# A change to a kernel

A Trainium2 kernel in Tile for eight cores. Each change is traced through the code before it is run; then its result is given, and at the end why.

## The inputs

From the reference program:

~~~python
kernel_name = 'mk_early_fusion_d1_tok_img1024_r4_b0065a'
~~~

The reference program's inputs, by name, type and shape, before any split over the cores:

~~~text
x: bfloat16 [16, 3, 112, 112]
txt: bfloat16 [16, 32, 256]
L0_tok_Wp: bfloat16 [768, 256]
L0_tok_bp: bfloat16 [256]
L0_tok_ln1_g: bfloat16 [768]
L0_tok_ln1_b: bfloat16 [768]
L0_tok_ln2_g: bfloat16 [256]
L0_tok_ln2_b: bfloat16 [256]
L0_attn_qkv_w: bfloat16 [3072, 256]
L0_attn_out_w: bfloat16 [256, 1024]
L0_attn_bias_p: bfloat16 [16, 1, 1]
L0_attn_bias_a: bfloat16 [16, 1, 1]
L0_attn_rope_freqs: bfloat16 [32]
L0_ffn_w_gate: bfloat16 [768, 256]
L0_ffn_w_up: bfloat16 [768, 256]
L0_ffn_w_down: bfloat16 [256, 768]
~~~

## The kernel

This version passes the check below.

~~~python
import math
from concourse import mybir, bass
BF = mybir.dt.bfloat16
F32 = mybir.dt.float32
I16 = mybir.dt.int16
U16 = mybir.dt.uint16
I32 = mybir.dt.int32
ALU = mybir.AluOpType
ACTF = mybir.ActivationFunctionType
AX = mybir.AxisListType
ET = mybir.EngineType
EIGHT = ("core_a", "core_b", "hbm")
GROUPS = [list(range(8))]
EPS = 1e-5
def input_shard_spec():
    return {
        "x": (EIGHT, None, None, None),
        "txt": (EIGHT, None, None),
        "L0_attn_qkv_w": (EIGHT, None),
        "L0_attn_out_w": (EIGHT, None),
        "L0_ffn_w_gate": (EIGHT, None),
        "L0_ffn_w_up": (EIGHT, None),
        "L0_ffn_w_down": (EIGHT, None),
    }
def raw(ap, dims, off=0):
    return bass.AP(ap.tensor, ap.offset + off, dims)
def bc(ap, axis, n):
    dims = [list(d) for d in ap.ap]
    dims.insert(axis, [0, n])
    return raw(ap, dims)
def kernel(tc, ins, outs):
    nc = tc.nc
    V, S, P, T = nc.vector, nc.scalar, nc.gpsimd, nc.tensor
    out = outs[0]
    with tc.sbuf_pool(name="sb", bufs=1) as sb, tc.psum_pool(name="ps", bufs=1) as ps, \
            tc.manual_schedule(engines={ET.PE, ET.Activation, ET.DVE, ET.Pool}):
        def st(shape, dt, name):
            return sb.tile(shape, dt, name=name)
        def pt(bank, shape, dt, name):
            return ps.tile(shape, dt, name=name, tag=f"b{bank}", bufs=1)
        def gather(dst, src):
            with tc.collective(replica_groups=GROUPS, shared_outs=[dst], sems=1) as cc:
                inc = cc.remote_dma_broadcast_einops(dst, src, remote_sem=cc.sems[0], repeat="R p f -> S p R f")
                cc.wait_inc(cc.sems[0], inc, acquire=[dst])
        idb = st([128, 128], BF, "idb")
        V.memset(idb[:], 0.0)
        P.affine_select(out=idb[:], in_=idb[:], compare_op=ALU.not_equal, fill=1.0, base=0,
                        pattern=[[-1, 128]], channel_multiplier=1)
        one = st([128, 256], BF, "one")
        V.memset(one[:], 1.0)
        xnat = st([42, 1792], BF, "xnat")
        nc.sync.dma_start(out=xnat[:], in_=ins["x"].rearrange("b c (hi ph) w -> (b c hi) (ph w)", ph=16))
        wqn = st([128, 3, 256], BF, "wqn")
        S.dma_start(out=wqn[:], in_=ins["L0_attn_qkv_w"].rearrange("(j p) d -> p j d", p=128))
        wp = st([128, 2, 3, 256], BF, "wp")
        nc.sync.dma_start(out=wp[:], in_=raw(ins["L0_tok_Wp"][:, :], [[768, 128], [384 * 256, 2], [1, 768]]))
        gb1 = st([128, 2, 2, 3], BF, "gb1")
        for i, nm in enumerate(["L0_tok_ln1_g", "L0_tok_ln1_b"]):
            P.dma_start(out=gb1[:, i], in_=raw(ins[nm][:], [[3, 128], [384, 2], [1, 3]]))
        frq = st([128, 1], BF, "frq")
        P.dma_start(out=frq[:], in_=raw(ins["L0_attn_rope_freqs"][:], [[0, 4], [1, 32], [1, 1]]))
        pab = st([81, 2, 16], BF, "pab")
        for i, nm in enumerate(["L0_attn_bias_p", "L0_attn_bias_a"]):
            nc.sync.dma_start(out=pab[:, i], in_=raw(ins[nm].rearrange("h a b -> (h a b)"), [[0, 81], [1, 16]]))
        bp = st([1, 256], BF, "bp")
        nc.sync.dma_start(out=bp[:], in_=ins["L0_tok_bp"][:].rearrange("(a d) -> a d", a=1))
        rows = st([98, 2, 256], BF, "rows")
        for i, nm in enumerate(["L0_tok_ln2_g", "L0_tok_ln2_b"]):
            nc.sync.dma_start(out=rows[:, i], in_=raw(ins[nm][:], [[0, 98], [1, 256]]))
        txt = st([64, 256], BF, "txt")
        nc.sync.dma_start(out=txt[:], in_=ins["txt"].rearrange("b s d -> (b s) d"))
        won = st([32, 1024], BF, "won")
        nc.sync.dma_start(out=won[:], in_=ins["L0_attn_out_w"][:, :])
        wgu = st([96, 2, 256], BF, "wgu")
        nc.sync.dma_start(out=wgu[:, 0], in_=ins["L0_ffn_w_gate"][:, :])
        nc.sync.dma_start(out=wgu[:, 1], in_=ins["L0_ffn_w_up"][:, :])
        wdn = st([128, 192], BF, "wdn")
        nc.sync.dma_start(out=wdn[:], in_=ins["L0_ffn_w_down"].rearrange("r (c i) -> (r c) i", c=4))
        pos = st([128, 81], F32, "pos")
        P.iota(pos[:], pattern=[[1, 81]], base=0, channel_multiplier=0, allow_small_or_imprecise_dtypes=True)
        dist = st([81, 81], F32, "dist")
        P.iota(dist[:], pattern=[[1, 81]], base=0, channel_multiplier=-1, allow_small_or_imprecise_dtypes=True)
        negsel = st([128, 4], F32, "negsel")
        V.memset(negsel[:], 0.0)
        kb8 = st([128, 16, 81], BF, "kb8")
        rlo = [st([128, 256], BF, f"rlo{i}") for i in range(2)]
        rhi = [st([128, 256], BF, f"rhi{i}") for i in range(2)]
        for i in range(2):
            P.memset(rhi[i][64:128].bitcast(F32), 0.0)
            P.memset(rlo[i][:].bitcast(F32), 0.0)
        P.memset(kb8[64:128], 0.0)
        for i in range(2):
            nc.sync.dma_start(out=rhi[i][49:81], in_=ins["txt"][i])
        wqs = [st([128, 384], BF, f"wqs{k}") for k in range(2)]
        wq = [st([128, 8, 384], BF, f"wq{k}") for k in range(2)]
        def enter(dsts):
            blk = tc.collective(replica_groups=GROUPS, shared_outs=dsts, sems=len(dsts))
            return blk, blk.__enter__()
        def send(cc, k, dst, src):
            return cc.remote_dma_broadcast_einops(dst, src, remote_sem=cc.sems[k], repeat="R p f -> S p R f")
        cw, ccw = enter([wq[0][:], wq[1][:]])
        epst = st([128, 1], F32, "epst")
        tiny = st([128, 1], BF, "tiny")
        mvf = st([81, 2, 2], F32, "mvf")
        mz = [st([128, 4, 81], BF, f"mz{u}") for u in range(2)]
        mx = [st([81, 4, 32], BF, f"mx{u}") for u in range(2)]
        idf = st([128, 128], F32, "idf")
        onef = st([4, 128], F32, "onef")
        mxx = st([128, 2], F32, "mxx")
        V.memset(epst[:], EPS)
        mhalf = st([128, 1], F32, "mhalf")
        V.memset(mhalf[:], -0.5)
        V.memset(tiny[:], 1.0 / 1024)
        V.memset(onef[:], 1.0)
        V.memset(mxx[:], 32767e-12)
        S.preload_act_table_set("trig_and_small")
        def ln_rstd(out_, var):
            S.activation(out_, var, ACTF.Ln, bias=epst[0:var.shape[0]])
            S.activation(out_, out_, ACTF.Exp, scale=-0.5)
        def pow_rstd(out_, var):
            V.tensor_scalar(out=var, in0=var, scalar1=EPS, scalar2=None, op0=ALU.add)
            P.tensor_tensor(out=out_, in0=var, in1=mhalf[0:var.shape[0]], op=ALU.pow)
        def warm(n, bank=7):
            wm = pt(bank, [128, 256], F32, "wm")
            for i in range(n):
                T.matmul(wm[:], lhsT=one[:, 0:128], rhs=one[:], start=True, stop=True)
        ch = [(h, c) for h in range(2) for c in range(3)]
        xr = [st([42, 7, 128], BF, f"xr{h}") for h in range(2)]
        ptx = [pt(2 + h, [128, 7, 42], BF, f"ptx{h}") for h in range(2)]
        ptr = [pt(k, [128, 384], BF, f"ptr{k}") for k in range(2)]
        xT = [st([128, 3, 98], BF, f"xT{h}") for h in range(2)]
        xsq = [st([128, 3, 98], BF, f"xsq{h}") for h in range(2)]
        xv = xnat[:].rearrange("p (h a w c) -> p h w a c", h=2, a=8, w=7)
        warm(12)
        V.tensor_copy(xr[0][:].rearrange("p w (a c) -> p w a c", a=8), xv[:, 0])
        S.copy(xr[1][:].rearrange("p w (a c) -> p w a c", a=8), xv[:, 1])
        for h in range(2):
            for w in range(7):
                T.transpose(ptx[h][:, w], xr[h][:, w], idb[0:42, 0:42])
            for j in range(3):
                T.transpose(ptr[h][:, j * 128:(j + 1) * 128], wqn[:, j, h * 128:(h + 1) * 128], idb[:])
        def xcopy(h, cp):
            for i in range(2):
                cp(xT[h][:, :, i * 49:(i + 1) * 49].rearrange("p c (q w) -> p c q w", q=7),
                   ptx[h][:].rearrange("p w (i c q) -> p i c q w", i=2, c=3)[:, i])
        def wcopy(k):
            S.copy(wqs[k][:].rearrange("p (n d h) -> p n d h", n=6, h=2), ptr[k][:].rearrange("p (n h d) -> p n d h", n=6, h=2))
        gf = st([128, 2, 3], F32, "gf")
        xg = [st([128, 3, 98], BF, f"xg{h}") for h in range(2)]
        V.scalar_tensor_tensor(out=dist[:], in0=dist[:], scalar=-1.0, in1=dist[:], op0=ALU.mult, op1=ALU.max)
        for u in range(2):
            V.memset(mx[u][:], 0.0)
        xcopy(0, V.tensor_copy)
        wcopy(0)
        xcopy(1, S.copy)
        wcopy(1)
        V.scalar_tensor_tensor(out=xsq[0][:], in0=xT[0][:], scalar=1024.0 / 768, in1=xT[0][:], op0=ALU.mult, op1=ALU.mult)
        S.activation(xsq[1][:], xT[1][:], ACTF.Square, scale=math.sqrt(1024.0 / 768))
        V.tensor_copy(gf[:], gb1[:, 0])
        for q, (h, c) in enumerate(ch):
            V.tensor_scalar(out=xg[h][:, c], in0=xT[h][:, c], scalar1=gf[:, h, c:c + 1], scalar2=None, op0=ALU.mult)
        warm(1)
        pc = pt(5, [98, 256], F32, "pc")
        for q, (h, c) in enumerate(ch):
            T.matmul(pc[:], lhsT=gb1[:, 0, h, c:c + 1].to_broadcast([128, 98]), rhs=wp[:, h, c], start=(q == 0), stop=(q == 5))
        pst = pt(4, [98, 2], F32, "pst")
        for q, (h, c) in enumerate(ch):
            T.matmul(pst[:, 0:1], lhsT=xT[h][:, c], rhs=one[:, 0:1], start=(q == 0), stop=(q == 5))
        for q, (h, c) in enumerate(ch):
            T.matmul(pst[:, 1:2], lhsT=xsq[h][:, c], rhs=tiny[:], start=(q == 0), stop=(q == 5))
        acc = pt(3, [98, 256], F32, "acc")
        for q, (h, c) in enumerate(ch):
            T.matmul(acc[:], lhsT=xg[h][:, c], rhs=wp[:, h, c], start=(q == 0), stop=(q == 5))
        pb = pt(6, [98, 256], F32, "pb")
        for q, (h, c) in enumerate(ch):
            T.matmul(pb[:], lhsT=gb1[:, 1, h, c:c + 1].to_broadcast([128, 98]), rhs=wp[:, h, c], start=(q == 0), stop=False)
        T.matmul(pb[:], lhsT=one[0:1, 0:98], rhs=bp[:], start=False, stop=True)
        colg = st([98, 256], F32, "colg")
        S.copy(colg[:], pc[:])
        wso = st([128, 256], BF, "wso")
        wo = st([128, 8, 256], BF, "wo")
        pwo = pt(2, [128, 256], BF, "pwo")
        wor = st([32, 1024], BF, "wor")
        S.copy(wor[:].rearrange("p (n d h) -> p n d h", n=16, h=2), won[:].rearrange("p (n h d) -> p n d h", n=16, h=2))
        for p in range(8):
            T.transpose(pwo[:, p * 32:(p + 1) * 32], wor[:, p * 128:(p + 1) * 128], idb[0:32, 0:32])
        S.copy(wso[:], pwo[:])
        incs = [send(ccw, k, wq[k][:], wqs[k][:]) for k in range(2)]
        pa = st([81, 2, 16], F32, "pa")
        pa8 = st([81, 16], F32, "pa8")
        for t in range(2):
            P.tensor_scalar(out=pa[:, t].rearrange("p (u j g) -> p u g j", u=2, j=4),
                            in0=pab[:, t].rearrange("p (u g j) -> p u g j", u=2, g=2), scalar1=0.01, scalar2=None, op0=ALU.max)
        P.tensor_scalar(out=pa8[:], in0=pa[:, 0], scalar1=-8.0, scalar2=None, op0=ALU.mult)
        for q in range(4):
            P.affine_select(out=negsel[:], in_=negsel[:], compare_op=ALU.not_equal, fill=-1.0, base=-32 * q, pattern=[[-1, 4]], channel_multiplier=1)
        kb = st([81, 16, 81], F32, "kb")
        def kb_mul(u):
            P.tensor_tensor(out=kb[:, u * 8:(u + 1) * 8], in0=bc(dist[:], 1, 8), in1=bc(pa[:, 1, u * 8:(u + 1) * 8], 2, 81), op=ALU.mult)
        def kb_ln(u):
            S.activation(kb[:, u * 8:(u + 1) * 8], kb[:, u * 8:(u + 1) * 8], ACTF.Ln, bias=1.0)
        def kb_scale(u):
            P.tensor_tensor(out=kb8[0:81, u * 8:(u + 1) * 8], in0=kb[:, u * 8:(u + 1) * 8], in1=bc(pa8[:, u * 8:(u + 1) * 8], 2, 81), op=ALU.mult)
        l1 = st([98, 4], F32, "l1")
        frf = st([128, 1], F32, "frf")
        ang = st([128, 81], F32, "ang")
        ki = st([128, 2, 81], I32, "ki")
        kf = st([128, 2, 81], F32, "kf")
        rd = st([128, 2, 81], F32, "rd")
        tabs = st([128, 2, 2, 81], BF, "tabs")
        b6B = st([64, 6], F32, "b6B")
        mvB = st([64, 2], F32, "mvB")
        xnB = st([64, 256], BF, "xnB")
        y = st([98, 256], F32, "y")
        a2 = bc(ang[:], 1, 2)
        V.tensor_copy(frf[:], frq[:])
        V.bn_stats(out=b6B[:], in_=txt[:])
        V.tensor_scalar(out=l1[:, 0:1], in0=pst[:, 0:1], scalar1=-1.0 / 768, scalar2=None, op0=ALU.mult)
        V.tensor_scalar(out=ang[:], in0=pos[:], scalar1=frf[:], scalar2=None, op0=ALU.mult)
        V.scalar_tensor_tensor(out=l1[:, 1:2], in0=l1[:, 0:1], scalar=l1[:, 0:1], in1=pst[:, 1:2], op0=ALU.mult, op1=ALU.subtract)
        V.tensor_scalar(out=ki[:, 0], in0=ang[:], scalar1=1.0 / (2 * math.pi), scalar2=0.25, op0=ALU.mult, op1=ALU.add)
        V.tensor_scalar(out=l1[:, 2:3], in0=l1[:, 1:2], scalar1=-1.0, scalar2=0.0, op0=ALU.mult, op1=ALU.max)
        V.tensor_scalar(out=ki[:, 1], in0=ang[:], scalar1=1.0 / (2 * math.pi), scalar2=0.0, op0=ALU.mult, op1=ALU.add)
        pow_rstd(l1[:, 3:4], l1[:, 2:3])
        V.tensor_copy(kf[:], ki[:])
        V.scalar_tensor_tensor(out=y[:], in0=colg[:], scalar=l1[:, 0:1], in1=acc[:], op0=ALU.mult, op1=ALU.add)
        V.scalar_tensor_tensor(out=rd[:], in0=kf[:], scalar=-6.28125, in1=a2, op0=ALU.mult, op1=ALU.add)
        V.scalar_tensor_tensor(out=y[:], in0=y[:], scalar=l1[:, 3:4], in1=pb[:], op0=ALU.mult, op1=ALU.add)
        V.scalar_tensor_tensor(out=rd[:], in0=kf[:], scalar=-(2 * math.pi - 6.28125), in1=rd[:], op0=ALU.mult, op1=ALU.add)
        b6 = st([98, 6], F32, "b6")
        mv2 = st([98, 2], F32, "mv2")
        V.bn_stats(out=b6[:], in_=y[:])
        V.tensor_scalar(out=rd[:, 0], in0=rd[:, 0], scalar1=0.5 * math.pi, scalar2=3.141592, op0=ALU.add, op1=ALU.min)
        V.bn_aggr(out=mv2[:], in_=b6[:])
        V.tensor_scalar(out=rd[:], in0=rd[:], scalar1=3.141592, scalar2=-3.141592, op0=ALU.min, op1=ALU.max)
        r2 = st([98, 2], F32, "r2")
        pow_rstd(r2[:, 0:1], mv2[:, 1:2])
        for i in range(2):
            S.activation(tabs[:, :, i], rd[:], ACTF.Sin)
        S.preload_act_table_set("natural_log_exp_and_others")
        V.scalar_tensor_tensor(out=y[:], in0=y[:], scalar=mv2[:, 0:1], in1=rows[:, 0], op0=ALU.subtract, op1=ALU.mult)
        kb_mul(0)
        V.bn_aggr(out=mvB[:], in_=b6B[:])
        pow_rstd(mvB[:, 1:2], mvB[:, 1:2])
        hA = st([98, 256], F32, "hA")
        V.scalar_tensor_tensor(out=hA[:], in0=y[:], scalar=r2[:, 0:1], in1=rows[:, 1], op0=ALU.mult, op1=ALU.add)
        mv3 = st([98, 2], F32, "mv3")
        b63 = st([98, 6], F32, "b63")
        V.bn_stats(out=b63[:], in_=hA[:])
        V.bn_aggr(out=mv3[:], in_=b63[:])
        ln_rstd(r2[:, 1:2], mv3[:, 1:2])
        xnA = st([98, 256], BF, "xnA")
        V.tensor_scalar(out=xnA[:], in0=hA[:], scalar1=mv3[:, 0:1], scalar2=r2[:, 1:2], op0=ALU.subtract, op1=ALU.mult)
        V.tensor_scalar(out=xnB[:], in0=txt[:], scalar1=mvB[:, 0:1], scalar2=mvB[:, 1:2], op0=ALU.subtract, op1=ALU.mult)
        kb_ln(0)
        hi = st([98, 256], BF, "hi")
        lo = st([98, 256], BF, "lo")
        S.copy(hi[:], hA[:])
        kb_mul(1)
        for k in range(2):
            ccw.wait_inc(ccw.sems[k], incs[k], acquire=[wq[k][:]])
        cw.__exit__(None, None, None)
        co_, cco = enter([wo[:]])
        inco = send(cco, 0, wo[:], wso[:])
        kb_scale(0)
        warm(21)
        def dequant_scales(src, nblk, n, name):
            sc = st([n, nblk], F32, name + "sc")
            inv = st([n, nblk], F32, name + "inv")
            V.tensor_reduce(out=sc[:], in_=src, axis=AX.X, op=ALU.max, apply_absolute_value=True)
            V.tensor_scalar(out=sc[:], in0=sc[:], scalar1=1.0 / 7.0, scalar2=1e-12, op0=ALU.mult, op1=ALU.max)
            V.reciprocal(out=inv[:], in_=sc[:])
            qi = st([n, nblk, 32], I16, name + "qi")
            return src, sc, inv, qi
        def dequant_q(src, sc, inv, qi):
            P.tensor_tensor(out=qi[:], in0=src, in1=bc(inv[:], 2, 32), op=ALU.mult)
            return sc, qi
        def dequant(nblk, n, name, sc, qi):
            dq = st([n, nblk, 32], BF, name + "dq")
            V.tensor_scalar(out=qi[:], in0=qi[:], scalar1=7.0, scalar2=-8.0, op0=ALU.min, op1=ALU.max)
            P.tensor_tensor(out=dq[:], in0=qi[:], in1=bc(sc[:], 2, 32), op=ALU.mult)
            return dq[:].rearrange("p b e -> p (b e)")
        xnT = st([128, 2, 2, 81], BF, "xnT")
        for nm, xn, n, o, w, bk in (("A", xnA, 98, 0, 49, 0), ("B", xnB, 64, 49, 32, 1)):
            px = pt(bk, [128, 2, 98], BF, "px" + nm)
            for k in range(2):
                T.transpose(px[:, k, 0:n], xn[:, k * 128:(k + 1) * 128], idb[0:n, 0:n])
            for k in range(2):
                V.tensor_copy(xnT[:, k, :, o:o + w], px[:, k, 0:n].rearrange("p (i t) -> p i t", i=2))
        dgs = dequant_scales(wgu[:].rearrange("p t (b e) -> p (t b) e", e=32), 16, 96, "dgu")
        for i in range(2):
            nc.sync.dma_start(out=rhi[i][0:49], in_=hi[i * 49:(i + 1) * 49])
        vv = st([81, 2, 16, 64], BF, "vv")
        OT = st([128, 8, 2, 81], BF, "OT")
        wqf = [w[:].rearrange("p r f -> p (r f)") for w in wq]
        wqx = [f.rearrange("p (n h) -> p n h", h=2) for f in wqf]
        qk = [st([128, 2, 2, 2, 2, 81], BF, f"qk{u}") for u in range(2)]
        rr = [st([128, 2, 2, 2, 2, 81], BF, f"rr{u}") for u in range(2)]
        ra = [st([128, 2, 2, 2, 2, 81], BF, f"ra{u}") for u in range(2)]
        rb = [st([128, 2, 2, 2, 2, 81], BF, f"rb{u}") for u in range(2)]
        ptl = [st([81, 4, 4, 81], BF, f"pt{u}") for u in range(2)]
        sbk = [None, None]
        tbk = [None, None]
        def project_qk(u):
            for t in range(2):
                for g in range(2):
                    pp = pt(u * 4 + t * 2 + g, [128, 2, 162], F32, "pp")
                    for h in range(2):
                        for k in range(2):
                            T.matmul(pp[:, h], lhsT=wqx[k][:, (t * 4 + u * 2 + g) * 128:(t * 4 + u * 2 + g + 1) * 128, h],
                                     rhs=xnT[:, k].rearrange("p i s -> p (i s)"), start=(k == 0), stop=(k == 1))
                    S.copy(qk[u][:, :, t, g].rearrange("p h i s -> p h (i s)"), pp[:])
        def project_v(u, imgs, banks):
            for i, b in zip(imgs, banks):
                pv = pt(b, [81, 512], F32, "pvp")
                for k in range(2):
                    T.matmul(pv[:], lhsT=xnT[:, k, i], rhs=wqf[k][:, 2048 + u * 512:2048 + (u + 1) * 512], start=(k == 0), stop=(k == 1))
                S.copy(vv[:, i, u * 8:(u + 1) * 8].rearrange("p h d -> p (h d)"), pv[:])
        def rope_mul(u, eng, dst, c, ts):
            for t in ts:
                tb = tabs[:, c].rearrange("p i s -> p (i s)")
                a, b, n = (dst[u][:, :, t], qk[u][:, :, t], 2) if t < 2 else (dst[u][:], qk[u][:], 4)
                f = "p h g i s -> p h g (i s)" if t < 2 else "p h t g i s -> p (h t) g (i s)"
                eng.tensor_tensor(out=a.rearrange(f), in0=b.rearrange(f), in1=bc(bc(tb, 1, 2), 1, n), op=ALU.mult)
        def rope_half(u, eng, dst, c, t, g):
            tb = tabs[:, c].rearrange("p i s -> p (i s)")
            f = "p h i s -> p h (i s)"
            eng.tensor_tensor(out=dst[u][:, :, t, g].rearrange(f), in0=qk[u][:, :, t, g].rearrange(f), in1=bc(tb, 1, 2), op=ALU.mult)
        def rope_add(u, ts, eng=(V, V)):
            for t in ts:
                x0, x1, y0, y1 = ((w[u][:, h, t] if t < 2 else w[u][:, h]) for w in (ra, rb) for h in range(2))
                r0, r1 = ((rr[u][:, h, t] if t < 2 else rr[u][:, h]) for h in range(2))
                eng[0].tensor_tensor(out=r0, in0=x0, in1=y1, op=ALU.subtract)
                eng[1].tensor_tensor(out=r1, in0=x1, in1=y0, op=ALU.add)
        def scores(u, lq, rq, banks, last, js=range(4)):
            for g in range(2):
                for i in range(2):
                    for h in range(2):
                        for j in js:
                            pr = slice(j * 32, (j + 1) * 32)
                            T.matmul(banks[j][:, g * 2 + i], lhsT=rr[u][pr, h, lq, g, i], rhs=rr[u][pr, h, rq, g, i],
                                     start=(g == 0 and i == 0 and h == 0), stop=False, skip_group_check=True)
            if last is not None:
                bias(u, banks, last, js)
        def bias(u, banks, last, js=range(4)):
            for j in js:
                T.matmul(banks[j][:], lhsT=idb[:, 0:81], rhs=bc(kb8[:, u * 8 + j * 2:u * 8 + j * 2 + 2], 2, 2),
                         start=False, stop=last, skip_group_check=True)
        def s_pass(u):
            sbk[u] = [pt(j, [81, 4, 81], F32, f"s{j}") for j in range(4)]
            scores(u, 0, 1, sbk[u], True)
        def row_max(u, js=range(4)):
            for j in js:
                V.tensor_reduce(out=mx[u][:, j, 0:4], in_=sbk[u][j][:], axis=AX.X, op=ALU.max)
        def neg_max_t(u, js, bank, spare=None, c=324):
            r = slice(32 * js[0], 32 * js[-1] + 32)
            if spare is None:
                pm = pt(bank, [128, 81], BF, "pm")[r]
            else:
                pm = spare[r, c:c + 42].bitcast(BF)[:, 0:81]
            T.transpose(pm, mx[u][:, js[0]:js[-1] + 1].rearrange("p j a -> p (j a)"), idb[0:81, 0:81])
            return pm
        def neg_max_m(u, js, pm):
            r = slice(32 * js[0], 32 * js[-1] + 32)
            V.tensor_tensor(out=mz[u][r], in0=bc(pm, 1, 4), in1=bc(negsel[r], 2, 81), op=ALU.mult)
        def t_pass(u, js=range(4)):
            if tbk[u] is None:
                tbk[u] = [None] * 4
            for j in js:
                tbk[u][j] = pt(j if u else 4 + j, [81, 4, 81], F32, f"t{j}")
            scores(u, 1, 0, tbk[u], None if u == 0 else False, js)
        def t_exp(u, js=range(4)):
            for j in js:
                r = slice(32 * j, 32 * j + 32)
                T.matmul(tbk[u][j][:], lhsT=one[r, 0:81], rhs=mz[u][r], start=False, stop=True, skip_group_check=True)
            for j in js:
                S.activation(ptl[u][:, j], tbk[u][j][:], ACTF.Exp, scale=0.125)
        lns = [[st([128, 4, 81], F32, f"lns{u}{i}") for i in range(2)] for u in range(2)]
        po = [[None] * 2, [None] * 2]
        pzs = [[None] * 2, [None] * 2]
        pot = [[None] * 2, [None] * 2]
        def warm_in(t, n):
            for i in range(n):
                T.matmul(t[:, 324:512], lhsT=one[:, 0:128], rhs=one[:, 0:188], start=True, stop=True)
        def pv_mm(u, i, jp):
            if jp == 0:
                if pot[u][i] is None:
                    pot[u][i] = pt(4 + i * 2, [128, 512], F32, "po")
                po[u][i] = pot[u][i][:, 0:324].rearrange("p (a s) -> p a s", a=4)
                pzs[u][i] = pt(5 + i * 2, [128, 4, 81], F32, "pz")
            for g in range(2):
                for e in range(2):
                    j = jp * 2 + e
                    pr = slice(e * 64, (e + 1) * 64)
                    T.matmul(pzs[u][i][pr, g * 2 + jp], lhsT=one[0:81, 0:64], rhs=ptl[u][:, j, g * 2 + i], start=True, stop=True)
                    T.matmul(po[u][i][pr, g * 2 + jp], lhsT=vv[:, i, u * 8 + g * 4 + j], rhs=ptl[u][:, j, g * 2 + i], start=True, stop=True)
        def pv_ln(u, jps=None):
            for f, sc_ in ((ACTF.Ln, 1.0), (ACTF.Exp, -1.0)):
                for i in range(2):
                    src = pzs[u][i] if f == ACTF.Ln else lns[u][i]
                    a, b = (x[:] if jps is None else x[:].rearrange("p (g j) s -> p g j s", j=2)[:, :, jps] for x in (lns[u][i], src))
                    S.activation(a, b, f, scale=sc_)
        def norm(u, i, jp=None):
            o, a, b = OT[:, u * 4:(u + 1) * 4, i], po[u][i], lns[u][i][:]
            if jp is not None:
                o, a, b = (x.rearrange("p (g j) s -> p g j s", j=2)[:, :, jp] for x in (o, a, b))
            V.tensor_tensor(out=o, in0=a, in1=b, op=ALU.mult)
        project_qk(0)
        project_qk(1)
        for t in range(2):
            rope_half(0, P, rb, 1, t, 0)
            rope_mul(0, V, ra, 0, [t])
            rope_half(0, V, rb, 1, t, 1)
            rope_add(0, [t])
        kb_ln(1)
        for t in range(2):
            rope_mul(1, P, rb, 1, [t])
        kb_scale(1)
        project_v(0, (0, 1), (4, 5))
        s_pass(0)
        t_pass(0)
        rope_mul(1, V, ra, 0, [2])
        row_max(0)
        pvt = [pt(i, [81, 512], F32, "pvp") for i in range(2)]
        for i in range(2):
            for k in range(2):
                T.matmul(pvt[i][:], lhsT=xnT[:, k, i], rhs=wqf[k][:, 2560:3072], start=(k == 0), stop=(k == 1))
                if i == 1 and k == 0:
                    pm0 = neg_max_t(0, range(4), 2)
            S.copy(vv[:, i, 8:16].rearrange("p h d -> p (h d)"), pvt[i][:])
        bias(0, tbk[0], False)
        rope_add(1, [0])
        neg_max_m(0, range(4), pm0)
        rope_add(1, [1], (P, V))
        dgq = dequant_q(*dgs)
        t_exp(0)
        s_pass(1)
        dns = dequant_scales(wdn[:].rearrange("p (b e) -> p b e", e=32), 6, 128, "ddn")
        V.tensor_tensor(out=lo[:], in0=hA[:], in1=hi[:], op=ALU.subtract)
        for i in range(2):
            nc.sync.dma_start(out=rlo[i][0:49], in_=lo[i * 49:(i + 1) * 49])
        dnq = dequant_q(*dns)
        dgu = dequant(16, 96, "dgu", *dgq)
        cco.wait_inc(cco.sems[0], inco, acquire=[wo[:]])
        co_.__exit__(None, None, None)
        A, B = range(0, 2), range(2, 4)
        row_max(1)
        for jp in range(2):
            pv_mm(0, 0, jp)
        pot[0][1] = pt(6, [128, 512], F32, "po")
        pmA = neg_max_t(1, A, 0, pot[0][1])
        for jp in range(2):
            pv_mm(0, 1, jp)
        pv_ln(0)
        neg_max_m(1, A, pmA)
        t_pass(1, A)
        pmB = neg_max_t(1, B, 0, pot[0][1], 366)
        t_exp(1, A)
        ddn = dequant(6, 128, "ddn", *dnq)
        norm(0, 0)
        neg_max_m(1, B, pmB)
        t_pass(1, B)
        norm(0, 1)
        t_exp(1, B)
        V.tensor_copy(idf[:], idb[:])
        h2b = [pt(i, [128, 512], F32, f"h2p{i}") for i in range(2)]
        h2p = [b[0:81, 0:256] for b in h2b]
        def project_out(i, ps_):
            for p in ps_:
                T.matmul(h2p[i], lhsT=OT[:, p, i], rhs=wo[:, :, p * 32:(p + 1) * 32], start=False, stop=(p == 7), skip_group_check=True)
        def residual(i):
            T.matmul(h2p[i], lhsT=idb[:, 0:81], rhs=rhi[i][:], start=True, stop=False, skip_group_check=True)
            T.matmul(h2p[i], lhsT=idb[:, 0:81], rhs=rlo[i][:], start=False, stop=False, skip_group_check=True)
        for i in range(2):
            pv_mm(1, i, 0)
        pv_ln(1, 0)
        wst = st([128, 16, 36], BF, "wst")
        wall = st([128, 8, 16, 36], BF, "wall")
        pw2 = h2b[0][:, 256:448].bitcast(BF)
        for t in range(4):
            T.transpose(pw2[:, t * 96:(t + 1) * 96], dgu[:, t * 128:(t + 1) * 128], idb[0:96, 0:96])
        pd2 = h2b[1][:, 256:448].rearrange("p (m q) -> p m q", m=6)
        for c in range(4):
            pick = raw(idb[:], [list(idb[:].ap[0]), [4, 32]], c)
            for m in range(6):
                T.matmul(pd2[c * 32:(c + 1) * 32, m], lhsT=ddn.rearrange("p (q m) -> p q m", m=6)[:, :, m], rhs=pick, start=True, stop=True)
        for i in range(2):
            pv_mm(1, i, 1)
        pv_ln(1, 1)
        V.tensor_copy(wst[:, :, 0:24].rearrange("p q (a m) -> p a q m", a=4), pw2.rearrange("p (a q m) -> p a q m", a=4, m=6))
        V.tensor_copy(wst[:, :, 24:36].rearrange("p q (m e) -> p m q e", m=6), pd2.rearrange("p m (q e) -> p m q e", e=2))
        g8 = st([128, 8, 2], F32, "g8")
        wallf = wall[:].rearrange("p r q x -> p r (q x)")
        cf, ccf = enter([wallf, g8[:]])
        incw = send(ccf, 0, wallf, wst[:].rearrange("p q x -> p (q x)"))
        for i in range(2):
            norm(1, i, 0)
        for i in range(2):
            norm(1, i, 1)
        for i in range(2):
            residual(i)
            project_out(i, (0, 1, 2, 3, 4, 6, 5, 7))
        h2 = st([81, 2, 256], F32, "h2")
        b6f = st([81, 2, 6], F32, "b6f")
        ab = [st([81, 256], F32, f"ab{i}") for i in range(2)]
        xn = [st([81, 256], F32, f"xn4{i}") for i in range(2)]
        dmx = st([81, 2], F32, "dmx")
        r4 = st([81, 2], F32, "r4")
        def xn_f(i):
            V.tensor_scalar(out=xn[i][:], in0=h2p[i], scalar1=mvf[:, i, 0:1], scalar2=r4[:, i:i + 1], op0=ALU.subtract, op1=ALU.mult)
        for i in range(2):
            V.bn_stats(out=b6f[:, i], in_=h2p[i])
            V.bn_aggr(out=mvf[:, i], in_=b6f[:, i])
            S.activation(ab[i][:], h2p[i], ACTF.Abs, scale=-1.0, bias=mvf[:, i, 0:1])
            ln_rstd(r4[:, i:i + 1], mvf[:, i, 1:2])
        V.tensor_reduce(out=dmx[:, 0:1], in_=ab[0][:], axis=AX.X, op=ALU.max)
        xn_f(0)
        V.tensor_reduce(out=dmx[:, 1:2], in_=ab[1][:], axis=AX.X, op=ALU.max)
        V.tensor_tensor(out=mxx[0:81], in0=dmx[:], in1=r4[:], op=ALU.mult)
        S.preload_act_table_set("sigmoid_and_others")
        xn_f(1)
        for i in range(2):
            S.copy(h2[:, i], h2p[i])
        warm(20, 6)
        px4 = [pt(2 + i, [128, 2, 82], F32, f"px4{i}") for i in range(2)]
        def xn_t(i):
            for k in range(2):
                T.transpose(px4[i][:, k, 0:81], xn[i][:, k * 128:(k + 1) * 128], idf[0:81, 0:81])
        xn_t(0)
        QM = 1.0 / 32767.0
        incg = send(ccf, 1, g8[:], mxx[:])
        ccf.wait_inc(ccf.sems[1], incg, acquire=[g8[:]])
        ccf.wait_inc(ccf.sems[0], incw, acquire=[wallf])
        cf.__exit__(None, None, None)
        g1 = st([128, 1], F32, "g1")
        V.tensor_reduce(out=g1[:], in_=g8[:], axis=AX.XY, op=ALU.max)
        pm1 = pt(7, [128, 128], F32, "pm1")
        T.transpose(pm1[:], g1[:].to_broadcast([128, 128]), idf[:])
        xn_t(1)
        gm = st([128, 1], F32, "gm")
        V.tensor_reduce(out=gm[:], in_=pm1[:], axis=AX.X, op=ALU.max)
        rg = st([128, 1], F32, "rg")
        V.reciprocal(out=rg[:], in_=gm[:])
        sx = st([128, 2], F32, "sx")
        ni = [st([128, 2, 81], I16, f"ni{i}") for i in range(2)]
        nT = [st([128, 2, 81], BF, f"nT{i}") for i in range(2)]
        flo = st([128, 4], F32, "flo")
        for i in range(2):
            V.tensor_scalar(out=ni[i][:], in0=px4[i][:, :, 0:81], scalar1=rg[:], scalar2=32767.0, op0=ALU.mult, op1=ALU.mult)
            V.tensor_copy(nT[i][:], ni[i][:])
        P.tensor_scalar(out=sx[:, 0:1], in0=gm[:], scalar1=QM, scalar2=None, op0=ALU.mult)
        P.tensor_scalar(out=sx[:, 1:2], in0=rg[:], scalar1=32767.0, scalar2=None, op0=ALU.mult)
        P.tensor_scalar(out=flo[:, 0:2], in0=sx[:, 1:2].to_broadcast([128, 2]), scalar1=1e-12, scalar2=None, op0=ALU.mult)
        P.tensor_scalar(out=flo[:, 2:3], in0=flo[:, 0:1], scalar1=32767.0, scalar2=None, op0=ALU.mult)
        P.tensor_scalar(out=flo[:, 3:4], in0=flo[:, 2:3], scalar1=sx[:, 1:2], scalar2=None, op0=ALU.mult)
        warm(5, 6)
        wgf = wall[:].rearrange("p r q x -> p (r q) x")
        e8 = [st([128, 8, 4], F32, f"e8{k}") for k in range(2)]
        ce, cce = enter([e[:] for e in e8])
        pgu = [[None] * 2, [None] * 2]
        for i in range(2):
            for t in range(2):
                pq = pt(4 + i * 2 + t, [128, 6, 81], F32, f"gu{t}{i}")
                for m in range(6):
                    for k in range(2):
                        T.matmul(pq[:, m], lhsT=wgf[:, :, (t * 2 + k) * 6 + m], rhs=nT[i][:, k], start=(k == 0), stop=(k == 1))
                pgu[t][i] = pq
        fl = "p m t -> p (m t)"
        warm(16, 0)
        lm = [st([128, 2, 2], F32, f"lm{k}") for k in range(2)]
        gs = [pgu[0][c][:].rearrange(fl) for c in range(2)]
        us = [pgu[1][c][:].rearrange(fl) for c in range(2)]
        sg, ag, au, sl, pr = ([st([128, 486], F32, f"{n}{c}") for c in range(2)] for n in ("sg", "ag", "au", "sl", "pr"))
        for c in range(2):
            for m, src in enumerate((gs[c], us[c])):
                V.tensor_reduce(out=lm[0][:, m, c:c + 1], in_=src, axis=AX.X, op=ALU.max, apply_absolute_value=True)
            S.activation(ag[c][:], gs[c], ACTF.Abs)
            S.activation(sg[c][:], gs[c], ACTF.Sigmoid, scale=sx[:, 0:1])
            S.activation(au[c][:], us[c], ACTF.Abs)
        def silu_max(c):
            V.tensor_tensor_reduce(out=sl[c][:], in0=ag[c][:], in1=sg[c][:], scale=1.0, scalar=flo[:, 2:3], op0=ALU.mult, op1=ALU.max, accum_out=lm[1][:, 0, c:c + 1])
        def prod_max(c):
            V.tensor_tensor_reduce(out=pr[c][:], in0=au[c][:], in1=sl[c][:], scale=1.0, scalar=flo[:, 3:4], op0=ALU.mult, op1=ALU.max, accum_out=lm[1][:, 1, c:c + 1])
        e1 = [st([128, 2], F32, f"e1{k}") for k in range(2)]
        em = [st([128, 2], F32, f"em{k}") for k in range(2)]
        pe = [pt(2 + k, [128, 2, 128], F32, f"pe{k}") for k in range(2)]
        sc = st([128, 4], F32, "sc")
        ri = st([128, 4], F32, "ri")
        def rank_max(k):
            V.tensor_reduce(out=e1[k][:], in_=e8[k][:].rearrange("p r (m c) -> p m r c", c=2), axis=AX.XY, op=ALU.max)
            for m in range(2):
                T.transpose(pe[k][:, m], e1[k][:, m:m + 1].to_broadcast([128, 128]), idf[:])
        def part_max(k):
            V.tensor_reduce(out=em[k][:], in_=pe[k][:], axis=AX.X, op=ALU.max)
        def scales():
            V.scalar_tensor_tensor(out=sc[:, 0:2], in0=em[0][:], scalar=QM, in1=flo[:, 0:2], op0=ALU.mult, op1=ALU.max)
            V.reciprocal(out=ri[:, 0:2], in_=sc[:, 0:2])
        co = st([128, 5], F32, "co")
        gq, uq, g2, oi = ([st([128, 486], I16, f"{n}{c}") for c in range(2)] for n in ("gq", "uq", "g2", "oi"))
        sf = [st([128, 486], F32, f"sf{c}") for c in range(2)]
        sq = [st([128, 486], U16, f"sq{c}") for c in range(2)]
        oT = [st([128, 6, 81], BF, f"oT{c}") for c in range(2)]
        ince = send(cce, 0, e8[0][:], lm[0][:].rearrange("p m c -> p (m c)"))
        cce.wait_inc(cce.sems[0], ince, acquire=[e8[0][:]])
        silu_max(0)
        silu_max(1)
        rank_max(0)
        prod_max(0)
        prod_max(1)
        part_max(0)
        scales()
        ince = send(cce, 1, e8[1][:], lm[1][:].rearrange("p m c -> p (m c)"))
        P.tensor_scalar(out=co[:, 0:1], in0=sc[:, 0:1], scalar1=sx[:, 0:1], scalar2=None, op0=ALU.mult)
        for c in range(2):
            S.activation(gq[c][:], gs[c], ACTF.Copy, scale=ri[:, 0:1])
            S.activation(sf[c][:], gq[c][:], ACTF.Sigmoid, scale=co[:, 0:1])
        V.tensor_scalar(out=co[:, 4:5], in0=sc[:, 0:1], scalar1=32767.0 / 65536, scalar2=None, op0=ALU.mult)
        S.activation(uq[1][:], us[1], ACTF.Copy, scale=ri[:, 1:2])
        def f_sq(c):
            V.tensor_scalar(out=sq[c][:], in0=sf[c][:], scalar1=65536.0, scalar2=65535.0, op0=ALU.mult, op1=ALU.min)
        cce.wait_inc(cce.sems[1], ince, acquire=[e8[1][:]])
        ce.__exit__(None, None, None)
        warm(13, 0)
        rank_max(1)
        V.tensor_scalar(out=uq[0][:], in0=us[0], scalar1=ri[:, 1:2], scalar2=None, op0=ALU.mult)
        part_max(1)
        f_sq(0)
        V.reciprocal(out=ri[:, 2:4], in_=em[1][:])
        V.tensor_tensor(out=co[:, 1:2], in0=ri[:, 2:3], in1=co[:, 4:5], op=ALU.mult)
        V.tensor_scalar(out=co[:, 2:3], in0=em[1][:, 0:1], scalar1=sc[:, 1:2], scalar2=ri[:, 3:4], op0=ALU.mult, op1=ALU.mult)
        warm(18, 0)
        chunks = ((0, 0, 81), (1, 0, 81))
        fo = st([81, 2, 256], BF, "fo")
        gat = [st([81, 8, 256], BF, f"gat{i}") for i in range(2)]
        pds = [pt(k, [81, 256], F32, f"pd{k}") for k in range(2)]
        def tok(t, c, a, b):
            return t[c][:].rearrange("p (m t) -> p m t", m=6)[:, :, a:b]
        def down(k):
            c, a, b = chunks[k]
            for m in range(6):
                T.matmul(pds[k][a:b], lhsT=oT[c][:, m, a:b], rhs=wgf[:, :, 24 + m * 2:26 + m * 2], start=(m == 0), stop=(m == 5))
        def finish(k):
            c, a, b = chunks[k]
            V.scalar_tensor_tensor(out=fo[a:b, c], in0=pds[k][a:b], scalar=co[a:b, 3:4], in1=h2[a:b, c], op0=ALU.mult, op1=ALU.add)
        def requant(k):
            c, a, b = chunks[k]
            V.scalar_tensor_tensor(out=tok(g2, c, a, b), in0=tok(gq, c, a, b), scalar=co[:, 1:2], in1=tok(sq, c, a, b), op0=ALU.mult, op1=ALU.mult)
            if k == 0:
                f_sq(1)
                P.tensor_scalar(out=co[:, 3:4], in0=em[1][:, 1:2], scalar1=sx[:, 0:1], scalar2=sx[:, 0:1], op0=ALU.mult, op1=ALU.mult)
                P.tensor_scalar(out=co[:, 3:4], in0=co[:, 3:4], scalar1=QM, scalar2=None, op0=ALU.mult)
            V.scalar_tensor_tensor(out=tok(oi, c, a, b), in0=tok(g2, c, a, b), scalar=co[:, 2:3], in1=tok(uq, c, a, b), op0=ALU.mult, op1=ALU.mult)
            if c:
                V.tensor_copy(oT[c][:, :, a:b], tok(oi, c, a, b))
            else:
                S.copy(oT[c][:, :, a:b], tok(oi, c, a, b))
            down(k)
        requant(0)
        requant(1)
        finish(0)
        finish(1)
        chunks = ((0, 0, 81), (1, 0, 64), (1, 64, 81))
        with tc.collective(replica_groups=GROUPS, shared_outs=[gat[c][a:b] for c, a, b in chunks], sems=3) as cc:
            incs = [cc.remote_dma_broadcast_einops(gat[c][a:b], fo[a:b, c], remote_sem=cc.sems[k], repeat="R p f -> S p R f")
                    for k, (c, a, b) in enumerate(chunks)]
            for k, (c, a, b) in enumerate(chunks):
                cc.wait_inc(cc.sems[k], incs[k], acquire=[gat[c][a:b]])
        for k, (c, a, b) in enumerate(chunks):
            dst = raw(out[:, :, :], [[256, b - a], [2 * 81 * 256, 8], [1, 256]], (c * 81 + a) * 256)
            (nc.scalar if k == 1 else nc.sync).dma_start(out=dst, in_=gat[c][a:b])
~~~

## The check

Each version is built for the chip and then run in the instruction-level simulator with its race detector on. The run must end, and the outputs must be finite and agree with the reference within bounds. A version can fail by a data race, a semaphore race, a deadlock, NaN or inf, wrong values, a read of memory that it has not written, or a refusal by the build. The simulator fills memory that was never written with NaN and refuses most reads of bytes that still belong to an earlier tile. Tile gives a tile its slot at its first write; tiles of one tag take their slots in the order in which the code first writes them, while other ready work may be reordered; a deadlock over slots is found when the kernel is built.

## Change 1, to the kernel above

~~~diff
--- before.py
+++ after.py
@@ -80,15 +80,15 @@
         P.iota(pos[:], pattern=[[1, 81]], base=0, channel_multiplier=0, allow_small_or_imprecise_dtypes=True)
         dist = st([81, 81], F32, "dist")
         P.iota(dist[:], pattern=[[1, 81]], base=0, channel_multiplier=-1, allow_small_or_imprecise_dtypes=True)
-        negsel = st([128, 4], F32, "negsel")
-        V.memset(negsel[:], 0.0)
-        kb8 = st([128, 16, 81], BF, "kb8")
+        sel = st([128, 4], F32, "sel")
+        kb8f = st([128, 1296], BF, "kb8")
+        kb8 = kb8f[:].rearrange("p (h k) -> p h k", h=16)
         rlo = [st([128, 256], BF, f"rlo{i}") for i in range(2)]
         rhi = [st([128, 256], BF, f"rhi{i}") for i in range(2)]
         for i in range(2):
             P.memset(rhi[i][64:128].bitcast(F32), 0.0)
             P.memset(rlo[i][:].bitcast(F32), 0.0)
-        P.memset(kb8[64:128], 0.0)
+        P.memset(kb8f[64:128].bitcast(F32), 0.0)
         for i in range(2):
             nc.sync.dma_start(out=rhi[i][49:81], in_=ins["txt"][i])
         wqs = [st([128, 384], BF, f"wqs{k}") for k in range(2)]
@@ -120,10 +120,10 @@
         def pow_rstd(out_, var):
             V.tensor_scalar(out=var, in0=var, scalar1=EPS, scalar2=None, op0=ALU.add)
             P.tensor_tensor(out=out_, in0=var, in1=mhalf[0:var.shape[0]], op=ALU.pow)
-        def warm(n, bank=7):
+        def warm(n, bank=7, w=256):
             wm = pt(bank, [128, 256], F32, "wm")
             for i in range(n):
-                T.matmul(wm[:], lhsT=one[:, 0:128], rhs=one[:], start=True, stop=True)
+                T.matmul(wm[:, 0:w], lhsT=one[:, 0:128], rhs=one[:, 0:w], start=True, stop=True)
         ch = [(h, c) for h in range(2) for c in range(3)]
         xr = [st([42, 7, 128], BF, f"xr{h}") for h in range(2)]
         ptx = [pt(2 + h, [128, 7, 42], BF, f"ptx{h}") for h in range(2)]
@@ -137,6 +137,7 @@
         for h in range(2):
             for w in range(7):
                 T.transpose(ptx[h][:, w], xr[h][:, w], idb[0:42, 0:42])
+        for h in range(2):
             for j in range(3):
                 T.transpose(ptr[h][:, j * 128:(j + 1) * 128], wqn[:, j, h * 128:(h + 1) * 128], idb[:])
         def xcopy(h, cp):
@@ -151,21 +152,21 @@
         for u in range(2):
             V.memset(mx[u][:], 0.0)
         xcopy(0, V.tensor_copy)
-        wcopy(0)
         xcopy(1, S.copy)
-        wcopy(1)
         V.scalar_tensor_tensor(out=xsq[0][:], in0=xT[0][:], scalar=1024.0 / 768, in1=xT[0][:], op0=ALU.mult, op1=ALU.mult)
         S.activation(xsq[1][:], xT[1][:], ACTF.Square, scale=math.sqrt(1024.0 / 768))
+        wcopy(0)
+        wcopy(1)
         V.tensor_copy(gf[:], gb1[:, 0])
         for q, (h, c) in enumerate(ch):
             V.tensor_scalar(out=xg[h][:, c], in0=xT[h][:, c], scalar1=gf[:, h, c:c + 1], scalar2=None, op0=ALU.mult)
-        warm(1)
+        warm(1, w=96)
+        pst = pt(4, [98, 2], F32, "pst")
+        for q, (h, c) in enumerate(ch):
+            T.matmul(pst[:, 0:1], lhsT=xT[h][:, c], rhs=one[:, 0:1], start=(q == 0), stop=(q == 5))
         pc = pt(5, [98, 256], F32, "pc")
         for q, (h, c) in enumerate(ch):
             T.matmul(pc[:], lhsT=gb1[:, 0, h, c:c + 1].to_broadcast([128, 98]), rhs=wp[:, h, c], start=(q == 0), stop=(q == 5))
-        pst = pt(4, [98, 2], F32, "pst")
-        for q, (h, c) in enumerate(ch):
-            T.matmul(pst[:, 0:1], lhsT=xT[h][:, c], rhs=one[:, 0:1], start=(q == 0), stop=(q == 5))
         for q, (h, c) in enumerate(ch):
             T.matmul(pst[:, 1:2], lhsT=xsq[h][:, c], rhs=tiny[:], start=(q == 0), stop=(q == 5))
         acc = pt(3, [98, 256], F32, "acc")
@@ -185,15 +186,13 @@
         for p in range(8):
             T.transpose(pwo[:, p * 32:(p + 1) * 32], wor[:, p * 128:(p + 1) * 128], idb[0:32, 0:32])
         S.copy(wso[:], pwo[:])
-        incs = [send(ccw, k, wq[k][:], wqs[k][:]) for k in range(2)]
         pa = st([81, 2, 16], F32, "pa")
         pa8 = st([81, 16], F32, "pa8")
         for t in range(2):
             P.tensor_scalar(out=pa[:, t].rearrange("p (u j g) -> p u g j", u=2, j=4),
                             in0=pab[:, t].rearrange("p (u g j) -> p u g j", u=2, g=2), scalar1=0.01, scalar2=None, op0=ALU.max)
         P.tensor_scalar(out=pa8[:], in0=pa[:, 0], scalar1=-8.0, scalar2=None, op0=ALU.mult)
-        for q in range(4):
-            P.affine_select(out=negsel[:], in_=negsel[:], compare_op=ALU.not_equal, fill=-1.0, base=-32 * q, pattern=[[-1, 4]], channel_multiplier=1)
+        incs = [send(ccw, k, wq[k][:], wqs[k][:]) for k in range(2)]
         kb = st([81, 16, 81], F32, "kb")
         def kb_mul(u):
             P.tensor_tensor(out=kb[:, u * 8:(u + 1) * 8], in0=bc(dist[:], 1, 8), in1=bc(pa[:, 1, u * 8:(u + 1) * 8], 2, 81), op=ALU.mult)
@@ -222,6 +221,7 @@
         V.tensor_scalar(out=l1[:, 2:3], in0=l1[:, 1:2], scalar1=-1.0, scalar2=0.0, op0=ALU.mult, op1=ALU.max)
         V.tensor_scalar(out=ki[:, 1], in0=ang[:], scalar1=1.0 / (2 * math.pi), scalar2=0.0, op0=ALU.mult, op1=ALU.add)
         pow_rstd(l1[:, 3:4], l1[:, 2:3])
+        kb_mul(0)
         V.tensor_copy(kf[:], ki[:])
         V.scalar_tensor_tensor(out=y[:], in0=colg[:], scalar=l1[:, 0:1], in1=acc[:], op0=ALU.mult, op1=ALU.add)
         V.scalar_tensor_tensor(out=rd[:], in0=kf[:], scalar=-6.28125, in1=a2, op0=ALU.mult, op1=ALU.add)
@@ -239,9 +239,9 @@
             S.activation(tabs[:, :, i], rd[:], ACTF.Sin)
         S.preload_act_table_set("natural_log_exp_and_others")
         V.scalar_tensor_tensor(out=y[:], in0=y[:], scalar=mv2[:, 0:1], in1=rows[:, 0], op0=ALU.subtract, op1=ALU.mult)
-        kb_mul(0)
         V.bn_aggr(out=mvB[:], in_=b6B[:])
         pow_rstd(mvB[:, 1:2], mvB[:, 1:2])
+        kb_mul(1)
         hA = st([98, 256], F32, "hA")
         V.scalar_tensor_tensor(out=hA[:], in0=y[:], scalar=r2[:, 0:1], in1=rows[:, 1], op0=ALU.mult, op1=ALU.add)
         mv3 = st([98, 2], F32, "mv3")
@@ -249,20 +249,21 @@
         V.bn_stats(out=b63[:], in_=hA[:])
         V.bn_aggr(out=mv3[:], in_=b63[:])
         ln_rstd(r2[:, 1:2], mv3[:, 1:2])
+        V.tensor_scalar(out=xnB[:], in0=txt[:], scalar1=mvB[:, 0:1], scalar2=mvB[:, 1:2], op0=ALU.subtract, op1=ALU.mult)
         xnA = st([98, 256], BF, "xnA")
         V.tensor_scalar(out=xnA[:], in0=hA[:], scalar1=mv3[:, 0:1], scalar2=r2[:, 1:2], op0=ALU.subtract, op1=ALU.mult)
-        V.tensor_scalar(out=xnB[:], in0=txt[:], scalar1=mvB[:, 0:1], scalar2=mvB[:, 1:2], op0=ALU.subtract, op1=ALU.mult)
         kb_ln(0)
         hi = st([98, 256], BF, "hi")
         lo = st([98, 256], BF, "lo")
         S.copy(hi[:], hA[:])
-        kb_mul(1)
+        kb_ln(1)
         for k in range(2):
             ccw.wait_inc(ccw.sems[k], incs[k], acquire=[wq[k][:]])
         cw.__exit__(None, None, None)
         co_, cco = enter([wo[:]])
         inco = send(cco, 0, wo[:], wso[:])
         kb_scale(0)
+        kb_scale(1)
         warm(21)
         def dequant_scales(src, nblk, n, name):
             sc = st([n, nblk], F32, name + "sc")
@@ -281,13 +282,14 @@
             P.tensor_tensor(out=dq[:], in0=qi[:], in1=bc(sc[:], 2, 32), op=ALU.mult)
             return dq[:].rearrange("p b e -> p (b e)")
         xnT = st([128, 2, 2, 81], BF, "xnT")
-        for nm, xn, n, o, w, bk in (("A", xnA, 98, 0, 49, 0), ("B", xnB, 64, 49, 32, 1)):
+        for nm, xn, n, o, w, bk in (("B", xnB, 64, 49, 32, 1), ("A", xnA, 98, 0, 49, 0)):
             px = pt(bk, [128, 2, 98], BF, "px" + nm)
             for k in range(2):
                 T.transpose(px[:, k, 0:n], xn[:, k * 128:(k + 1) * 128], idb[0:n, 0:n])
             for k in range(2):
                 V.tensor_copy(xnT[:, k, :, o:o + w], px[:, k, 0:n].rearrange("p (i t) -> p i t", i=2))
         dgs = dequant_scales(wgu[:].rearrange("p t (b e) -> p (t b) e", e=32), 16, 96, "dgu")
+        V.tensor_reduce(out=sel[:], in_=idb[:].rearrange("p (q a) -> p a q", a=32)[:, 0:4], axis=AX.X, op=ALU.max)
         for i in range(2):
             nc.sync.dma_start(out=rhi[i][0:49], in_=hi[i * 49:(i + 1) * 49])
         vv = st([81, 2, 16, 64], BF, "vv")
@@ -362,7 +364,7 @@
             return pm
         def neg_max_m(u, js, pm):
             r = slice(32 * js[0], 32 * js[-1] + 32)
-            V.tensor_tensor(out=mz[u][r], in0=bc(pm, 1, 4), in1=bc(negsel[r], 2, 81), op=ALU.mult)
+            V.scalar_tensor_tensor(out=mz[u][r], in0=bc(pm, 1, 4), scalar=-1.0, in1=bc(sel[r], 2, 81), op0=ALU.mult, op1=ALU.mult)
         def t_pass(u, js=range(4)):
             if tbk[u] is None:
                 tbk[u] = [None] * 4
@@ -411,11 +413,10 @@
             rope_half(0, P, rb, 1, t, 0)
             rope_mul(0, V, ra, 0, [t])
             rope_half(0, V, rb, 1, t, 1)
-            rope_add(0, [t])
-        kb_ln(1)
+        rope_add(0, [0])
+        rope_add(0, [1])
         for t in range(2):
             rope_mul(1, P, rb, 1, [t])
-        kb_scale(1)
         project_v(0, (0, 1), (4, 5))
         s_pass(0)
         t_pass(0)
@@ -514,10 +515,10 @@
             S.activation(ab[i][:], h2p[i], ACTF.Abs, scale=-1.0, bias=mvf[:, i, 0:1])
             ln_rstd(r4[:, i:i + 1], mvf[:, i, 1:2])
         V.tensor_reduce(out=dmx[:, 0:1], in_=ab[0][:], axis=AX.X, op=ALU.max)
-        xn_f(0)
         V.tensor_reduce(out=dmx[:, 1:2], in_=ab[1][:], axis=AX.X, op=ALU.max)
         V.tensor_tensor(out=mxx[0:81], in0=dmx[:], in1=r4[:], op=ALU.mult)
         S.preload_act_table_set("sigmoid_and_others")
+        xn_f(0)
         xn_f(1)
         for i in range(2):
             S.copy(h2[:, i], h2p[i])
@@ -591,15 +592,15 @@
             for m in range(2):
                 T.transpose(pe[k][:, m], e1[k][:, m:m + 1].to_broadcast([128, 128]), idf[:])
         def part_max(k):
-            V.tensor_reduce(out=em[k][:], in_=pe[k][:], axis=AX.X, op=ALU.max)
+            V.tensor_reduce(out=em[k][:] if k else sc[:, 0:2], in_=pe[k][:], axis=AX.X, op=ALU.max)
         def scales():
-            V.scalar_tensor_tensor(out=sc[:, 0:2], in0=em[0][:], scalar=QM, in1=flo[:, 0:2], op0=ALU.mult, op1=ALU.max)
             V.reciprocal(out=ri[:, 0:2], in_=sc[:, 0:2])
         co = st([128, 5], F32, "co")
         gq, uq, g2, oi = ([st([128, 486], I16, f"{n}{c}") for c in range(2)] for n in ("gq", "uq", "g2", "oi"))
         sf = [st([128, 486], F32, f"sf{c}") for c in range(2)]
         sq = [st([128, 486], U16, f"sq{c}") for c in range(2)]
         oT = [st([128, 6, 81], BF, f"oT{c}") for c in range(2)]
+        P.tensor_scalar(out=lm[0][:], in0=lm[0][:], scalar1=QM, scalar2=flo[:, 0:1], op0=ALU.mult, op1=ALU.max)
         ince = send(cce, 0, e8[0][:], lm[0][:].rearrange("p m c -> p (m c)"))
         cce.wait_inc(cce.sems[0], ince, acquire=[e8[0][:]])
         silu_max(0)
@@ -624,9 +625,9 @@
         rank_max(1)
         V.tensor_scalar(out=uq[0][:], in0=us[0], scalar1=ri[:, 1:2], scalar2=None, op0=ALU.mult)
         part_max(1)
-        f_sq(0)
         V.reciprocal(out=ri[:, 2:4], in_=em[1][:])
         V.tensor_tensor(out=co[:, 1:2], in0=ri[:, 2:3], in1=co[:, 4:5], op=ALU.mult)
+        f_sq(0)
         V.tensor_scalar(out=co[:, 2:3], in0=em[1][:, 0:1], scalar1=sc[:, 1:2], scalar2=ri[:, 3:4], op0=ALU.mult, op1=ALU.mult)
         warm(18, 0)
         chunks = ((0, 0, 81), (1, 0, 81))
~~~

### Trace

1. Hunks in order.
 - `negsel` [128,4] becomes `sel` and loses its memset. `kb8` becomes a view of `kb8f` [128,1296], and its Pool memset goes through `bitcast(F32)`.
 - `warm` gains a width `w` (bank 7).
 - The transposes into `ptr` (b0, b1) move after all those into `ptx` (b2, b3).
 - `wcopy` moves after `xcopy(1)` and the Square. `warm(1, w=96)`. The first `pst` group (b4) goes ahead of `pc` (b5).
 - `send(ccw, ...)` moves below the `pa` work, and the `affine_select` loop goes.
 - `kb_mul(0)`, `kb_mul(1)`, `kb_ln(1)` and `kb_scale(1)` move earlier.
 - `xnB` goes before `xnA`, and `px` B (b1) before A (b0).
 - A DVE reduce writes `sel`. `neg_max_m` becomes a `scalar_tensor_tensor`.
 - `rope_add(0, ...)` moves out of its loop. `xn_f(0)` moves after `mxx`.
 - `part_max(0)` writes `sc[:, 0:2]`; a Pool `tensor_scalar` scales `lm[0]` before its send; `f_sq(0)` moves down.

2. `sel` values. The old loop filled -1.0 where p - 32q - a = 0 for q in 0..3, so at p mod 32 = a, a in 0..3. The new reduce views `idb` as "p (q a) -> p a q" with a=32, slices a to 0:4 and takes the maximum over q of `idb[p, 32q+a]`. For p=0, a=0, q=0 hits, giving 1. For p=65, a=1, q=2 hits, giving 1. For p=127, 127 mod 32 = 31, so all four are 0. The shapes are [128,4,4] to [128,4]. `sel` equals minus `negsel`, and every element is written, so the dropped memset is not needed.

3. `sel` ordering and use. Its DVE write stands after `dgs`, well before the first `neg_max_m(0, range(4), pm0)`, and `idb` was completed by Pool at the top. In `neg_max_m`, (pm · -1.0) · sel equals pm · negsel apart from the sign of zero. `bc(pm, 1, 4)` is [128,4,81] and `bc(sel[r], 2, 81)` is [128,4,81]. For js=A, r is 0:64; for B, 64:128; `pm`, `sel` and `mz` share those partitions. The Trainium skill allows VectorE one PSUM tensor input per instruction: `pm` is PSUM and `sel` is SBUF, so the operands are legal. Is a row of `pm` unwritten? `mx` is memset to 0 and the transpose covers all its columns, so no NaN enters through 0 · x.

4. `kb8f`. 1296 bf16 per partition are 2592 bytes, or 648 fp32, so the bitcast is whole. The view "p (h k)" with h=16 gives k=81. Rows 64:128 are zeroed by Pool; `kb_scale(u)` then writes rows 0:81 of heads 8u..8u+7, rows 64:81 included, later on Pool. `bias` reads all 128 rows: 0:81 from the scales and 81:128 from the memset. Does slicing an AP work where a tile stood? `xv` and `wgf` are views sliced in the same manner and `bc` needs only tensor, offset and dims, which an AP has.

5. `warm(1, w=96)` writes `wm[:, 0:96]` from `one[:, 0:96]`; nobody reads `wm`. Other calls keep 256.

6. Front end, engine order. PE: `ptx0`, `ptx1`, `ptr0`, `ptr1`, warm, `pst` column 0, `pc`, `pst` column 1, `acc`, `pb`, `pwo`. ScalarE: `xcopy(1)`, Square, `wcopy(0)`, `wcopy(1)`, colg, `wor`, `wso`. Can the two wait on each other? `xcopy(1)` needs `ptx1`; `wcopy` needs `ptr`; both stand earlier on PE. `pst` needs `xT`, which needs only those transposes. `acc` takes b3 after `xcopy(1)` reads it; `pwo` takes b2 after DVE's `xcopy(0)`. `colg` needs `pc`, which needs only DMA loads. All edges run forward.

7. `pst` accumulation. The first group over column 0 runs q=0..5 and ends; `pc` is in b5; the second group's start flag clears b4's bits but not data, and column 0's group is closed. By the skill's zero-region rule column 0 stays intact.

8. The bias chain. Pool: `pa`, `pa8`, send, pow of `l1`, `kb_mul(0)`, pow of `r2`, pow of `mvB`, `kb_mul(1)`, `enter([wo[:]])` and the send of `wso`, `kb_scale(0)`, `kb_scale(1)`. `kb_mul` reads `dist`, finished on DVE near the top, and `pa` from Pool. ScalarE: Sin, preload of the natural-log set, `ln_rstd`, `kb_ln(0)`, copy `hi`, `kb_ln(1)`. `kb_ln(1)` needs `kb_mul(1)`; `kb_scale(1)` needs `kb_ln(1)`. Does Pool hold up anything ScalarE needs first? `kb_mul(1)` depends on no later ScalarE work, and the pow of `mvB` needs DVE's `bn_aggr` of `b6B`. The stretch closes without a cycle. Both Ln calls run after the natural-log set is preloaded.

9. `send(ccw, ...)` moved. It still reads `wqs` after both `wcopy` calls and stands before the `wait_inc` pair; `incs` is assigned before its use. The semaphores and values are untouched, and `enter([wo[:]])` still follows the exit of `cw`.

10. `xnB` first. It needs `mvB[:, 1:2]` from Pool, whose pow needs DVE's earlier `tensor_scalar`. That is before `xnB` in DVE order. `px` B takes b1 and A takes b0, both freed by `wcopy`. The columns remain 49:81 and 0:49, so `xnT` is filled whole.

11. `rope_add(0, [0])` and `[1]` after the loop read `ra`, `rb` halves t=0 and t=1, all written in the loop: t has its own index, so t=1's products do not overwrite t=0's. `s_pass(0)` comes after both.

12. `xn_f(0)` after `mxx`. It reads `h2p[0]`, `mvf`, `r4`, written before; `xn_t(0)` comes after `xn_f(1)`. `h2p` is not rewritten before the S.copy into `h2`.

13. The scale change. Before: `sc = max(QM * em0, flo[:, 0:2])`, with em0 the maximum over ranks, chunks and partitions. Now each `lm[0]` element is max(QM·x, flo[:, 0:1]) first. Multiplication by positive QM with rounding is monotone, so the maximum commutes. Is `flo` the same on every partition and rank? `flo[:, 0:2]` is one broadcast `sx[:, 1:2]`, from `rg`, from `gm`, a maximum over the gathered `g8` and all partitions. Both columns and all cores agree. The values match the old `sc`.

14. That Pool instruction. In and out are `lm[0]` in SBUF, so the ban on GpSimd in PSUM is not met. The scalars are an immediate and a [128,1] fp32 column; ops mult and max. All four `lm[0]` entries are written by the DVE reduces over m, c in {0,1}, on 128 partitions. The send reads `lm[0]` after it in program order, and Tile tracks the dependence. `flo[:, 0:1]` came from Pool earlier; the Trainium skill warns that program order alone does not order Q7 cores, but partitions are the same here and Tile adds waits.

15. `part_max(0)` writes `sc[:, 0:2]`, [128,2] from `pe[0]` [128,2,128]; `scales()` reads it next, then `co` on Pool. Does anything still read `em[0]`? `co` and `requant` use `em[1]` only. `em[0]` is an allocated tile with no access. `sc` inside `dequant_scales` is local. `sc[:, 2:4]` is not read.

16. `f_sq(0)` reads `sf[0]` and precedes `requant(0)`, which reads `sq[0]`. It now stands after the `co[:, 1:2]` product, with which it shares nothing.

17. Weighing. No step leaves a fault. The riskiest new access is Pool's in-place scaling of `lm[0]` feeding `part_max(0)` into `sc`; it closes on `flo[:, 0:2]` being one broadcast global value, with the send following the scaling. What remains uncertain is the untouched `em[0]` and the immediate-with-column scalar form on Pool; neither line shows a failure. The forecast is a pass.

Verdict before the run: it passes the check (chance of passing: 89 in 100).

### Result

The version passed the check.

## Why change 1 passed

A near version read memory that it had not written, or went out of bounds:

~~~text
concourse.bass_interp.WorkerFailure: Worker process crashed during simulation: 1 (exit code 1), 2 (exit code 1), 3 (exit code 1), 4 (exit code 1), 5 (exit code 1)
Worker 1 raised RuntimeError: Attempt to read data for sbuf tensor kb_317 (id: 58) accessed memory that's uninitialized
(The other workers' errors are in this exception's `raised`, and on stderr.)
~~~

From that version to this one (the hunks that bear on the fault; 11 others are left out):

~~~diff
--- before.py
+++ after.py
@@ -244,4 +242,5 @@
         V.bn_aggr(out=mvB[:], in_=b6B[:])
         pow_rstd(mvB[:, 1:2], mvB[:, 1:2])
+        kb_mul(1)
         hA = st([98, 256], F32, "hA")
         V.scalar_tensor_tensor(out=hA[:], in0=y[:], scalar=r2[:, 0:1], in1=rows[:, 1], op0=ALU.mult, op1=ALU.add)
@@ -259,5 +258,4 @@
         S.copy(hi[:], hA[:])
         kb_ln(1)
-        kb_mul(1)
         for k in range(2):
             ccw.wait_inc(ccw.sems[k], incs[k], acquire=[wq[k][:]])
~~~

The easiest place to break was the order of the bias chain on `kb`. `kb_ln(u)` runs in place: ScalarE reads `kb[:, u * 8:(u + 1) * 8]`, and the only earlier writer of those bytes is `kb_mul(u)` on Pool. `kb` is never memset. The change moves `kb_ln(1)` up to just after `S.copy(hi[:], hA[:])`, so `kb_mul(1)` has to move above that. It does: it now stands right after `pow_rstd(mvB[:, 1:2], mvB[:, 1:2])`, and `kb_scale(1)` follows `kb_ln(1)`.

The near version had `kb_ln(1)` first and `kb_mul(1)` on the next line. Tile takes dependencies from the order in which the code writes accesses, so the Ln had no producer to wait for, and heads 8 to 15 of `kb` were read unwritten. The message names that tile, `kb_317`, as uninitialized; the heads follow from the code. The diff between the two versions removes that late `kb_mul(1)` and adds the early one.

In the kernel before the change, `kb_ln(1)` stood after `project_qk(1)`, far below `kb_mul(1)`.

The rule that a read needs an earlier write comes from the check and the message. The other risk, `part_max(0)` into `sc`, holds because `lm[0]` is scaled and floored with `flo[:, 0:1]` before its send.

On a chip. No chip run of this version is shown, and a pass in the simulator leaves that open.

The trace in hindsight. The forecast was right. Step 8 decided it: it places `kb_mul(1)` before `kb_ln(1)` and states the need. It dwelt on cycles rather than on first writes, but the order it listed is the protecting one.

Step 6 is incomplete where it says "`colg` needs `pc`, which needs only DMA loads". That holds for the operands of `pc`, but `pc` also sits on PE behind `warm` and the first `pst` group, which needs `xT`; the edges still run forward.

Step 17's doubts, the unaccessed `em[0]` and the immediate-with-column scalars on Pool, are settled for build and simulator.

To carry over. When in-place stages of a chain are hoisted one by one, check for each slice that its first writer still stands above its first reader in the code. Tile orders only against accesses already written.
